# A change to a kernel

A Trainium2 kernel in raw Bass. Each change is traced through the code before it is run; then its result is given, and at the end why.

## The inputs

The reference program's inputs, by name, type and shape:

~~~text
x: float32 [8, 1024, 512]
ctx_1024: float32 [8, 1024, 512]
g_xattn: float32 [1]
g_ffn: float32 [1]
L0_xattn_w_q: float32 [512, 512]
L0_xattn_w_k: float32 [512, 512]
L0_xattn_w_v: float32 [512, 512]
L0_ffn_W1: float32 [2048, 512]
L0_ffn_b1: float32 [2048]
L0_ffn_W2: float32 [512, 2048]
L0_ffn_b2: float32 [512]
~~~

## The kernel

This version passes the check below. Parts that the changes do not touch are left out, as marked.

~~~python
from contextlib import ExitStack
import math
import concourse.bass as bass
from concourse import mybir
ALU = mybir.AluOpType
ACT = mybir.ActivationFunctionType
AX = mybir.AxisListType
F32 = mybir.dt.float32
F16 = mybir.dt.float16
I32 = mybir.dt.int32
RMAX = bass.bass_isa.ReduceOp.max
RADD = bass.bass_isa.ReduceOp.add
P = 128
HI, LO = 0, 1
PASSES = ((HI, HI), (LO, HI), (HI, LO))
def gated_block(nc, x, ctxT, g_xattn, g_ffn, wqT, wkT, wv, w1T, b1c, w2T, b2, out):
    B, _, DC, S = ctxT.shape
    N, D = x.shape
    FC = b1c.shape[1]
    NT = N // P
    TB = S // P
    BODY = 2 * TB
    TURNS = NT // BODY
    GT = 4
    NG = NT // GT
    EPS = 1e-5
    NEG = -3.0e38
    XN = 2.0 ** 10
    TOP = 2.0 ** 13
    T_DOWN = 2.0 ** -18
    V_DOWN = 2.0 ** -22
    P_UP = 2.0 ** 14
    G_TOP = 2.0 ** 14
    TINY = 2.0 ** -40
    x_tiles = x.rearrange("(t p) d -> t p d", p=P)
    out_tiles = out.rearrange("(t p) d -> t p d", p=P)
    es = ExitStack()
    with es:
        def sb(name, shape, dt=F32):
            return es.enter_context(nc.sbuf_tensor(name, shape, dt))
        def ps(name, shape, dt=F32):
            return es.enter_context(nc.psum_tensor(name, shape, dt))
        def sem(name):
            return es.enter_context(nc.semaphore(name))
# ... lines 45 to 49 left out
        v_s = sb("v_s", [P, 2, 2, TB, D], F16)
        xnT = sb("xnT", [P, 2, 2, DC, 2 * P], F16)
        x_ring = sb("x_ring", [P, 8, D])
        xn32 = sb("xn32", [P, 2, D])
        xn_s = sb("xn_s", [P, 2, 2, D], F16)
        p32 = sb("p32", [P, S])
        p_s = sb("p_s", [P, 2, S], F16)
        pT = sb("pT", [P, 2, S], F16)
        x2_ring = sb("x2_ring", [P, 4, D])
        w1_s = sb("w1_s", [P, DC, FC * P], F16)
        w2_s = sb("w2_s", [P, FC, D], F16)
        WR = 3
        WCH = 1024
        w_in = sb("w_in", [P, WR, WCH])
        g32 = sb("g32", [P, 2, 4 * P])
        w_neg = g32[:, 1].bitcast(F16)
        b2_row = sb("b2_row", [P, D])
        b1_s = sb("b1_s", [P, FC])
        ident = sb("ident", [P, P], F16)
        causal = sb("causal", [P, P])
        bn6 = sb("bn6", [P, 2, 6])
        mv = sb("mv", [P, 2, 2])
        var_s = sb("var_s", [P, 2])
        rstd = sb("rstd", [P, 2])
        minus_half = sb("minus_half", [P, 1])
# ... lines 75 to 78 left out
        osc = sb("osc", [P, 2])
# ... lines 80 to 93 left out
        yT = ctx_s[:, 0, :, :, :].rearrange("p a c s -> p (a c s)") \
            .rearrange("p (g a c n) -> p g a c n", g=2, a=2, c=DC)
        v_old = v_s[:, 0, :, :, :].rearrange("p a t d -> p (a t d)")
        g_s = v_old[:, 0:4 * 2 * 512].rearrange("p (r a n) -> p r a n", r=4, a=2)
        y_out = v_old[:, 4096:8192].bitcast(F32).rearrange("p (t d) -> p t d", d=D)
        s_ps = ps("s_ps", [P, S])
        pT_ps = ps("pT_ps", [P, 2, S], F16)
        v_ps = ps("v_ps", [P, D])
        t_ps = ps("t_ps", [P, 2, 2 * P])
        o_ps = ps("o_ps", [P, D])
        pT32 = pT_ps[:, :, :].rearrange("p a n -> p (a n)").bitcast(F32)
        a_ps = y_ps = [s_ps[:, 0:D], s_ps[:, D:2 * D], pT32[:, 0:D], pT32[:, D:2 * D]]
        h_ps = [v_ps[:, :], t_ps[:, :, :].rearrange("p a n -> p (a n)")]
        x_in = [sem(f"x_in{i}") for i in range(8)]
        ctx_in = sem("ctx_in")
        w_qk_in = [sem(f"w_qk_in{c}") for c in range(DC)]
        w_v_in, small_in = sem("w_v_in"), sem("small_in")
        consts = sem("consts")
# ... lines 112 to 121 left out
        x_turned = [sem(f"x_turned{i}") for i in range(2)]
        turn_issued, turn_free = sem("turn_issued"), sem("turn_free")
        t_mm, t_hi, t_split = sem("t_mm"), sem("t_hi"), sem("t_split")
        v_mm, v_hi, v_split = sem("v_mm"), sem("v_hi"), sem("v_split")
        s_mm, s_masked, s_max, s_bias = sem("s_mm"), sem("s_masked"), sem("s_max"), sem("s_bias")
        p_exp, p_hi, p_split = sem("p_exp"), sem("p_hi"), sem("p_split")
        p_tr, pT_ready = sem("p_tr"), sem("pT_ready")
        pv_mm, o_inv, o_scaled, o_done = sem("pv_mm"), sem("o_inv"), sem("o_scaled"), sem("o_done")
        x2_stored = [sem(f"x2_stored{i}") for i in range(4)]
        w_loaded = [sem(f"w_loaded{i}") for i in range(WR)]
        w_summed, w_total, w_total_all, w_thresh = sem("w_summed"), sem("w_total"), sem("w_total_all"), sem("w_thresh")
        w_negs, w_ternary = sem("w_negs"), sem("w_ternary")
        x2_loaded = [sem(f"x2_loaded{i}") for i in range(8)]
        x2_biased = sem("x2_biased")
        h_mm, g_act, g_hi, g_split = sem("h_mm"), sem("g_act"), sem("g_hi"), sem("g_split")
# ... lines 137 to 140 left out
        def col(c, n=1):
            return sc[:, c:c + n]
        C_ALLW, C_AMAX = C_ALLA + 2, C_ALLA + 4
        PRODUCTS = {-5: (0, 1), -4: (2,), -3: (3,)}
        A_SLOT, C_SLOT = -3, -2
        ctx_batches = ctxT
        LN_LEAD, XT_LEAD, T_LEAD = 5, 4, 2
        FIRST_SLOT = -LN_LEAD
        W_PLAN = {NT - 15: "SSS", NT - 14: "SSS", NT - 13: "SSS", NT - 12: "SS", NT - 11: "TS", NT - 10: "TS",
                  NT - 9: "TS", NT - 8: "TS", NT - 7: "TS", NT - 6: "TT", NT - 5: "TT", NT - 4: "TT", NT - 3: "TT",
                  NT - 2: "TT", NT - 1: "T"}
        TOTAL_SLOTS = {NT - 12: 0, NT - 6: 1}
        FIRST_SPLITS = {-2: (0,), -1: (1, 2), 0: (3,)}
        CTX_SPLITS = {5: (0,), 6: (1, 2), 7: (3,)}
        def ctx_step(s):
            return s % TB
        W_CHUNKS = [(src, dst, k) for src, dst in ((w1T, w1_s), (w2T, w2_s)) for k in range(DC * FC * P // WCH)]
        NW = len(W_CHUNKS)
        W_STEPS = []
        for at, kinds in W_PLAN.items():
            for kind in kinds:
                W_STEPS.append((at, kind, sum(k == kind for _, k, _ in W_STEPS)))
        def w_turn(t, kind):
            return [(m, n) for m, (at, k, n) in enumerate(W_STEPS) if at == t and k == kind]
        def w_dst(n):
            _, dst, k = W_CHUNKS[n]
            return dst[:, :, :].rearrange("p a n -> p (a n)")[:, k * WCH:(k + 1) * WCH]
        def turned_before(it, s):
            return it * BODY * 16 + 16 * ((s + LN_LEAD) - (s + LN_LEAD) % 2)
        LN_STEPS = (2, 4, 7, 10)
        block = es.enter_context(nc.Block())
        @block.sync
        def _(sp):
            def load_x(tile):
                sp.dma_start(x_ring[:, tile], x_tiles[tile]).then_inc(x_in[tile], 16)
            load_x(0)
            for c in range(DC):
                sp.dma_start(wqk_in[:, 0, c], wqT[:, c]).then_inc(w_qk_in[c], 16)
                sp.dma_start(wqk_in[:, 1, c], wkT[:, c]).then_inc(w_qk_in[c], 16)
                if c < 2:
                    load_x(c + 1)
            sp.dma_start(wv32, wv).then_inc(w_v_in, 16)
            sp.dma_start(raw[:, :], ctx_batches[0].rearrange("p c s -> p (c s)")).then_inc(ctx_in, 16)
            for t in range(3, 8):
                load_x(t)
            def load_ctx(batch):
                sp.wait_ge(ctx_split, 4 * batch)
                sp.dma_start(raw[:, :], ctx_batches[batch].rearrange("p c s -> p (c s)")).then_inc(ctx_in, 16)
            def load_weights(m):
                if m >= WR:
                    _, kind, n = W_STEPS[m - WR]
                    sp.wait_ge(w_summed if kind == "S" else w_ternary, n + 1)
                src, _, k = W_CHUNKS[W_STEPS[m][2]]
                sp.dma_start(w_in[:, m % WR], src[:, k * WCH:(k + 1) * WCH]).then_inc(w_loaded[m % WR], 16)
            def load_x2(tile, u):
                sp.dma_start(x2_in[:, u], out_tiles[tile]).then_inc(x2_loaded[u], 16)
            def turn(k, r, dst):
                sp.wait_ge(xn_lo, k + 1)
                sp.sem_inc(turn_issued, 1)
                for a in (HI, LO):
                    sp.dma_start_transpose(dst[:, a], xn_s[:, r, a]).then_inc(x_turned[r], 16)
            def turn_row(it, s, last=False):
                t = it * BODY + s
                k = t + XT_LEAD
                if last and k >= NT:
                    turn(k, s % 2, yT[:, 0, :, :, (k - NT) * P:(k - NT + 1) * P])
                    return
                if s + XT_LEAD >= 4:
                    sp.wait_ge(t_mm, k - 2)
                    sp.sem_inc(turn_free, 1)
                pr, q = ((s + XT_LEAD) // 2) % 2, (s + XT_LEAD) % 2
                turn(k, s % 2, xnT[:, pr, :, :, q * P:(q + 1) * P])
            def slot(it, s, last=False):
                t = it * BODY + s
                if not last or t + XT_LEAD < NT + GT:
                    turn_row(it, s, last)
                if last:
                    for m, (at, _, _) in enumerate(W_STEPS):
                        if at == t:
                            load_weights(m)
                if not last or t + 7 < NT:
                    sp.wait_ge(o_done, t)
                    sp.dma_start(x_ring[:, (s + 7) % 8], x_tiles[t + 7]).then_inc(x_in[(s + 7) % 8], 16)
                sp.wait_ge(o_done, t)
                sp.dma_start(out_tiles[t - 1], x2_ring[:, (s - 1) % 4]).then_inc(x2_stored[(s - 1) % 4], 16)
                if s % TB == 7 and (not last or t + 9 < NT):
                    load_ctx(it * 2 + s // TB + 2)
            for i in range(4):
                sp.sem_inc(x2_stored[i], 16)
                sp.sem_inc(y_stored[i], 16)
            sp.sem_inc(y_done, GT)
            for s in range(-XT_LEAD, 1):
                turn_row(0, s)
            load_ctx(1)
            with sp.Fori(0, TURNS - 1) as it:
                for s in range(1, BODY + 1):
                    slot(it, s)
            for s in range(1, BODY + 1):
                slot(TURNS - 1, s, last=True)
                if s == BODY - 6:
                    sp.wait_ge(ctx_split, 4 * B)
                    for i in range(4):
                        sp.wait_ge(x2_stored[i], 2 * 16)
                        load_x2(i, i)
            for i in range(4):
                sp.wait_ge(x2_stored[i], 16 * (NT // 4 + 1))
            def group(it, gg, last=False):
                g = it * 2 + gg
                if not last or g + 1 < NG:
                    sp.wait_ge(y_done, (g + 1) * GT)
                    for i in range(GT):
                        load_x2(g * GT + GT + i, ((gg + 1) % 2) * GT + i)
                    sp.wait_ge(h_mm, g * FC + 1)
                    sp.sem_inc(turn_free, 1)
                    for i in range(GT):
                        turn(NT + GT + g * GT + i, i % 2, yT[:, (gg + 1) % 2, :, :, i * P:(i + 1) * P])
                for i in range(GT):
                    sp.wait_ge(y_done, (g + 1) * GT + i + 1)
                    sp.dma_start(out_tiles[g * GT + i], y_out[:, i]).then_inc(y_stored[i], 16)
            with sp.Fori(0, NG // 2 - 1) as it:
                group(it, 0)
                group(it, 1)
            group(NG // 2 - 1, 0, last=True)
            group(NG // 2 - 1, 1, last=True)
            for i in range(4):
                sp.wait_ge(y_stored[i], 16 * (NG + 1))
        @block.gpsimd
        def _(pool):
            g = nc.gpsimd
            g.memset(ident[:, :], 0.0).then_inc(consts, 1)
            g.memset(causal[:, :], 0.0).then_inc(consts, 1)
            g.memset(minus_half[:, :], -0.5).then_inc(consts, 1)
            pool.wait_ge(consts, 3)
            g.affine_select(out=ident[:, :], in_=ident[:, :], compare_op=ALU.not_equal, fill=1.0, base=0,
                            pattern=[[-1, P]], channel_multiplier=1).then_inc(consts, 1)
            g.affine_select(out=causal[:, :], in_=causal[:, :], compare_op=ALU.is_ge, fill=NEG, base=0,
                            pattern=[[-1, P]], channel_multiplier=1).then_inc(consts, 1)
            pool.wait_ge(small_in, 64)
            def norm(it, s, ctx_batch=None):
                k = it * BODY + s + LN_LEAD
                r = (s + LN_LEAD) % 2
                pool.wait_ge(ln_var, k + 1)
                g.tensor_tensor(rstd[:, r:r + 1], var_s[:, r:r + 1], minus_half[:, :], ALU.pow).then_inc(ln_rstd, 1)
                pool.wait_ge(xn_hi, k + 1)
                if ctx_batch is not None:
                    pool.wait_ge(ctx_max, ctx_batch + 1)
                if s + LN_LEAD >= 2:
                    pool.wait_ge(x_turned[r], turned_before(it, s))
                g.tensor_tensor(xn_s[:, r, LO], xn32[:, r], xn_s[:, r, HI], ALU.subtract).then_inc(xn_lo, 1)
            def slot(it, s, last=False):
                t = it * BODY + s
                reduce_ctx = s > 0 and ctx_step(s) == 3 and (not last or t + TB < NT)
                if not last or t + LN_LEAD < NT + GT:
                    norm(it, s, it * 2 + s // TB + 1 if reduce_ctx else None)
                if last and t + LN_LEAD >= NT and t + LN_LEAD < NT + GT:
                    add_bias(t + LN_LEAD - NT, t + LN_LEAD - NT)
                if reduce_ctx:
                    g.partition_all_reduce(call[:, :], cmax[:, :], P, RMAX).then_inc(ctx_max_all, 1)
                if last and t in TOTAL_SLOTS:
                    w = TOTAL_SLOTS[t]
                    pool.wait_ge(w_total, w + 1)
                    g.partition_all_reduce(wtot[:, 2 + w:3 + w], wtot[:, w:w + 1], P, RADD).then_inc(w_total_all, 1)
            def add_bias(tile, u):
                pool.wait_ge(xn_ready, NT + tile + 1)
                g.tensor_tensor(x2_in[:, u], x2_in[:, u], b2_row[:, :], ALU.add).then_inc(x2_biased, 1)
            for s in range(FIRST_SLOT, 1):
# ... lines 307 to 322 left out
            def group(it, gg):
                for i in range(GT):
                    tile = it * 2 * GT + gg * GT + GT + i
                    r = i % 2
                    pool.wait_ge(ln_var, NT + tile + 1)
                    g.tensor_tensor(rstd[:, r:r + 1], var_s[:, r:r + 1], minus_half[:, :], ALU.pow).then_inc(ln_rstd, 1)
                    pool.wait_ge(xn_hi, NT + tile + 1)
                    pool.wait_ge(x_turned[r], 16 * (NT + tile - i % 2))
                    g.tensor_tensor(xn_s[:, r, LO], xn32[:, r], xn_s[:, r, HI], ALU.subtract).then_inc(xn_lo, 1)
                    add_bias(tile, ((gg + 1) % 2) * GT + i)
            with pool.Fori(0, NG // 2 - 1) as it:
# ... lines 334 to 337 left out
        def _(act):
            a = nc.scalar
            act.dma_start(col(C_G0), g_xattn.partition_broadcast(P)).then_inc(small_in, 16)
            act.dma_start(col(C_G1), g_ffn.partition_broadcast(P)).then_inc(small_in, 16)
            act.dma_start(b1_s[:, :], b1c).then_inc(small_in, 16)
            act.dma_start(b2_row[:, :], b2.partition_broadcast(P)).then_inc(small_in, 16)
            act.wait_ge(small_in, 64)
            a.activation(col(C_TANH0, 2), col(C_G0, 2), ACT.Tanh).then_inc(tanh_done, 1)
            raw4 = raw[:, :].rearrange("p (c s) -> p c s", c=DC)
            def ctx_upper(batch, par, q):
                act.wait_ge(ctx_scaled, batch + 1)
                cols = slice(q * 2 * P, (q + 1) * 2 * P)
                a.activation(ctx_s[:, par, HI, :, cols], raw4[:, :, cols], ACT.Copy,
                             scale=csc[:, :]).then_inc(ctx_hi, 1)
            def softmax(it, s):
                t = it * BODY + s
                w = (s % TB + 1) * P
                r = s % 2
                act.wait_ge(s_bias, t + 1)
                act.wait_ge(p_split, t)
                a.activation(p32[:, 0:w], s_ps[:, 0:w], ACT.Exp, bias=ebias[:, r:r + 1],
                             scale=esc[:, (s // TB) % 2:(s // TB) % 2 + 1],
                             accum_out=rowsum[:, r:r + 1]).then_inc(p_exp, 1)
                act.wait_ge(p_exp, t + 1)
                act.wait_ge(p_tr, t)
                a.activation(p_s[:, HI, 0:w], p32[:, 0:w], ACT.Copy, scale=P_UP).then_inc(p_hi, 1)
            def sum_weight(m, n):
                act.wait_ge(w_loaded[m % WR], 16 * (m // WR + 1))
                a.activation(w_dst(n), w_in[:, m % WR], ACT.Abs, accum_out=wsum[:, n:n + 1]).then_inc(w_summed, 1)
            def slot(it, s, last=False):
                t = it * BODY + s
                if s >= 0 and (not last or t < NT):
                    softmax(it, s)
                if s >= -T_LEAD and (not last or t < NT - T_LEAD):
                    pr, h = ((s + T_LEAD) // 2) % 2, s % 2
                    act.wait_ge(t_mm, t + T_LEAD + 1)
                    a.activation(tT[:, pr, HI, 2 * h:2 * h + 2], t_ps[:, :, :], ACT.Copy,
                                 scale=T_DOWN).then_inc(t_hi, 1)
                if not last or t + LN_LEAD < NT + GT:
                    k = t + LN_LEAD
                    r = (s + LN_LEAD) % 2
                    act.wait_ge(xn_ready, k + 1)
                    if s + LN_LEAD >= 2:
                        act.wait_ge(x_turned[r], turned_before(it, s))
                    a.activation(xn_s[:, r, HI], xn32[:, r], ACT.Copy).then_inc(xn_hi, 1)
                if s > 0 and (not last or t + TB < NT):
                    for q in CTX_SPLITS.get(ctx_step(s), ()):
                        ctx_upper(it * 2 + s // TB + 1, (s // TB + 1) % 2, q)
                if s >= -1 and (not last or t + 1 < NT):
                    j, par = (s + 1) % TB, ((s + 1) // TB) % 2
                    act.wait_ge(v_mm, t + 2)
                    a.activation(v_s[:, par, HI, j], v_ps[:, :], ACT.Copy, scale=V_DOWN).then_inc(v_hi, 1)
                for m, n in w_turn(t, "S") if last else ():
                    sum_weight(m, n)
# ... lines 392 to 406 left out
            def hidden(F, f):
                act.wait_ge(h_mm, F + 1)
                if f >= 2:
                    act.wait_ge(g_split, F - 1)
                a.activation(g32[:, f % 2], h_ps[f % 2], ACT.Gelu, bias=b1_s[:, f % FC:f % FC + 1],
                             scale=1.0 / XN).then_inc(g_act, 1)
                act.wait_ge(g_act, F + 1)
                a.activation(g_s[:, f % 4, HI], g32[:, f % 2], ACT.Copy, scale=col(C_SG)).then_inc(g_hi, 1)
            def group(it, gg, last=False):
                for f in range(FC):
                    F = it * 2 * FC + gg * FC + f
                    if not last or F + 2 < NG * FC:
                        hidden(F + 2, f + 2)
                    if f in LN_STEPS and (not last or F + FC < NG * FC):
                        i = LN_STEPS.index(f)
                        k = NT + GT + (it * 2 + gg) * GT + i
                        act.wait_ge(xn_ready, k + 1)
                        act.wait_ge(x_turned[i % 2], 16 * (k - i % 2))
                        a.activation(xn_s[:, i % 2, HI], xn32[:, i % 2], ACT.Copy).then_inc(xn_hi, 1)
# ... lines 426 to 433 left out
        def _(dve):
            v = nc.vector
            links = [0]
            def linked(ins):
                links[0] += 1
                ins.then_inc(link, 1)
                dve.wait_ge(link, links[0])
            def power_scale(mx, pw, scale, top):
                linked(v.tensor_scalar(mx, mx, TINY, None, ALU.max))
                linked(v.tensor_scalar(pw.bitcast(I32), mx.bitcast(I32), 0x7F800000, None, ALU.bitwise_and))
                linked(v.reciprocal(scale, pw))
                linked(v.tensor_scalar(scale, scale, top, None, ALU.mult))
            raw4 = raw[:, :].rearrange("p (c s) -> p c s", c=DC)
            def ctx_lower(batch, par, q):
                dve.wait_ge(ctx_hi, 4 * batch + q + 1)
                cols = slice(q * 2 * P, (q + 1) * 2 * P)
                v.scalar_tensor_tensor(out=ctx_s[:, par, LO, :, cols], in0=raw4[:, :, cols], scalar=csc[:, :],
                                       in1=ctx_s[:, par, HI, :, cols], op0=ALU.mult,
                                       op1=ALU.subtract).then_inc(ctx_split, 1)
            def scale_wv():
# ... lines 454 to 459 left out
                power_scale(col(C_ALLW, 2), col(C_PW, 2), col(C_SW, 2), TOP)
                v.tensor_scalar(col(C_SG), col(C_SG), G_TOP / TOP, None, ALU.mult).then_inc(wv_scaled, 1)
                dve.wait_ge(tanh_done, 1)
                linked(v.tensor_scalar(col(C_FW), col(C_PW), col(C_TANH0), 1.0 / (P_UP * V_DOWN * TOP * TOP),
# ... lines 464 to 466 left out
            def wv_lower():
                dve.wait_ge(wv_hi, 1)
                v.scalar_tensor_tensor(out=wv_s[:, LO], in0=wv32, scalar=col(C_SW), in1=wv_s[:, HI],
                                       op0=ALU.mult, op1=ALU.subtract).then_inc(wv_split, 1)
            def ctx_half(h):
                return v.tensor_reduce(cmax[:, h:h + 1], raw[:, h * DC * S // 2:(h + 1) * DC * S // 2], AX.X, ALU.max,
                                       apply_absolute_value=True)
            def scale_first_ctx():
                dve.wait_ge(ctx_max_all, 1)
                linked(v.tensor_tensor(col(C_CM), call[:, 0:1], call[:, 1:2], ALU.max))
                power_scale(col(C_CM), col(C_CP), col(C_CR), TOP)
                v.tensor_copy(csc[:, :], col(C_CR)).then_inc(ctx_scaled, 1)
                dve.wait_ge(ctx_scaled, 1)
                linked(v.tensor_scalar(fsc[:, 0:1], col(C_FW), col(C_CP), None, ALU.mult))
                linked(v.tensor_scalar(esc[:, 0:1], col(C_EA), col(C_CP), None, ALU.mult))
            def scale_product():
                for n, half in enumerate((s_ps[:, :], pT32)):
                    dve.wait_ge(a_mm, n + 1)
                    ins = v.tensor_reduce(col(C_AMAX + n), half, AX.X, ALU.max, apply_absolute_value=True)
                ins.then_inc(amax, 1)
                dve.wait_ge(amax_all, 1)
                linked(v.tensor_tensor(col(C_MA), col(C_ALLA), col(C_ALLA + 1), ALU.max))
                power_scale(col(C_MA), col(C_PA), col(C_SA), TOP)
                v.tensor_scalar(col(C_EA), col(C_PA), 1.0 / (XN * T_DOWN * TOP * TOP * math.sqrt(D)), None,
                                ALU.mult).then_inc(a_scaled, 1)
                for m in range(DC):
                    dve.wait_ge(a_hi, m + 1)
                    v.scalar_tensor_tensor(out=a_s[:, LO, m], in0=a_ps[m], scalar=col(C_SA), in1=a_s[:, HI, m],
                                           op0=ALU.mult, op1=ALU.subtract).then_inc(a_split, 1)
            def ln_variance(k, r):
                v.bn_aggr(mv[:, r], bn6[:, r]).then_inc(aggr_done, 1)
                dve.wait_ge(aggr_done, k + 1)
                v.tensor_scalar(var_s[:, r:r + 1], mv[:, r, 1:2], EPS, XN ** -2, ALU.add, ALU.mult).then_inc(ln_var, 1)
            def ln_rows(k, r, src, free):
                dve.wait_ge(ln_rstd, k + 1)
                if free:
                    dve.wait_ge(xn_lo, k - 1)
                v.tensor_scalar(xn32[:, r], src, mv[:, r, 0:1], rstd[:, r:r + 1], ALU.subtract,
                                ALU.mult).then_inc(xn_ready, 1)
            def ctx_scale(batch, par, nth):
                dve.wait_ge(ctx_max_all, batch + 1)
                def after(ins, n):
                    ins.then_inc(link, 1)
                    dve.wait_ge(link, nth * 4 + links[0] + n)
# ... lines 511 to 519 left out
            def slot(it, s, last=False):
# ... lines 521 to 526 left out
                if norm:
                    if not last or k < NT:
                        src = x_ring[:, (s + LN_LEAD) % 8]
                        dve.wait_ge(x_in[(s + LN_LEAD) % 8], it * 2 * 16 + ((s + LN_LEAD) // 8 + 1) * 16)
                    else:
                        src = x2_in[:, k - NT]
                        dve.wait_ge(x2_loaded[k - NT], 16)
                if s >= 1:
                    w = ((s - 1) % TB + 1) * P
                    dve.wait_ge(p_tr, t)
                    v.tensor_copy(pT[:, :, 0:w], pT_ps[:, :, 0:w]).then_inc(pT_ready, 1)
                if norm:
                    v.bn_stats(bn6[:, rk], src).then_inc(bn_done, 1)
                if live:
                    dve.wait_ge(s_mm, t + 1)
                    diag = s_ps[:, i * P:(i + 1) * P]
                    v.tensor_tensor(diag, diag, causal[:, :], ALU.add).then_inc(s_masked, 1)
                    dve.wait_ge(s_masked, t + 1)
                    v.tensor_reduce(negmax[:, r:r + 1], s_ps[:, 0:(i + 1) * P], AX.X, ALU.max,
                                    negate=True).then_inc(s_max, 1)
                    dve.wait_ge(s_max, t + 1)
# ... lines 548 to 550 left out
                    v.tensor_scalar(ebias[:, r:r + 1], negmax[:, r:r + 1], esc[:, par:par + 1], None,
                                    ALU.mult).then_inc(s_bias, 1)
                elif norm:
                    dve.wait_ge(bn_done, k + 1)
                if norm:
                    ln_variance(k, rk)
                if live:
                    dve.wait_ge(p_hi, t + 1)
                    v.scalar_tensor_tensor(out=p_s[:, LO, 0:(i + 1) * P], in0=p32[:, 0:(i + 1) * P], scalar=P_UP,
                                           in1=p_s[:, HI, 0:(i + 1) * P], op0=ALU.mult,
                                           op1=ALU.subtract).then_inc(p_split, 1)
                if s >= -T_LEAD and (not last or t < NT - T_LEAD):
                    pr, h = ((s + T_LEAD) // 2) % 2, s % 2
                    dve.wait_ge(t_hi, t + T_LEAD + 1)
                    v.scalar_tensor_tensor(out=tT[:, pr, LO, 2 * h:2 * h + 2], in0=t_ps[:, :, :], scalar=T_DOWN,
                                           in1=tT[:, pr, HI, 2 * h:2 * h + 2], op0=ALU.mult,
# ... lines 567 to 571 left out
                if s >= 1:
                    q = (s - 1) % 2
                    v.reciprocal(rinv[:, q:q + 1], rowsum[:, q:q + 1]).then_inc(o_inv, 1)
                    dve.wait_ge(o_inv, t)
                    par = ((s - 1) // TB) % 2
                    v.tensor_scalar(osc[:, q:q + 1], rinv[:, q:q + 1], fsc[:, par:par + 1], None,
                                    ALU.mult).then_inc(o_scaled, 1)
                    dve.wait_ge(o_scaled, t)
                    dve.wait_ge(pv_mm, t)
                    dve.wait_ge(x2_stored[(s - 1) % 4], it * (BODY // 4) * 16 + ((s - 1) // 4 + 1) * 16)
                    v.scalar_tensor_tensor(out=x2_ring[:, (s - 1) % 4], in0=o_ps[:, :], scalar=osc[:, q:q + 1],
                                           in1=x_ring[:, (s - 1) % 8], op0=ALU.mult, op1=ALU.add).then_inc(o_done, 1)
                if s >= -1 and (not last or t + 1 < NT):
                    j, par = (s + 1) % TB, ((s + 1) // TB) % 2
                    dve.wait_ge(v_hi, t + 2)
                    v.scalar_tensor_tensor(out=v_s[:, par, LO, j], in0=v_ps[:, :], scalar=V_DOWN,
                                           in1=v_s[:, par, HI, j], op0=ALU.mult,
                                           op1=ALU.subtract).then_inc(v_split, 1)
                if s > 0 and (not last or t + TB < NT):
                    batch, c = it * 2 + s // TB + 1, ctx_step(s)
# ... lines 592 to 643 left out
            def hidden(F, f, bn_tile=None):
                if bn_tile is not None:
                    dve.wait_ge(bn_done, bn_tile + 1)
                dve.wait_ge(g_hi, F + 1)
                v.scalar_tensor_tensor(out=g_s[:, f % 4, LO], in0=g32[:, f % 2], scalar=col(C_SG),
                                       in1=g_s[:, f % 4, HI], op0=ALU.mult, op1=ALU.subtract).then_inc(g_split, 1)
            def group(it, gg, last=False):
                g = it * 2 + gg
                for f in range(FC):
                    F = g * FC + f
                    norm = f in LN_STEPS and (not last or F + FC < NG * FC)
                    if norm:
                        i = LN_STEPS.index(f)
                        u = ((gg + 1) % 2) * GT + i
                        k = NT + GT + g * GT + i
                        dve.wait_ge(x2_loaded[u], (it * 16 + 16) if gg == 0 else (it * 16 + 32))
                        v.bn_stats(bn6[:, i % 2], x2_in[:, u]).then_inc(bn_done, 1)
                    if not last or F + 2 < NG * FC:
                        hidden(F + 2, f + 2, k if norm else None)
                    if norm:
                        ln_variance(k, i % 2)
                        ln_rows(k, i % 2, x2_in[:, u], True)
                    if f == FC - 1:
                        for i in range(GT):
                            dve.wait_ge(y_mm, g * GT + i + 1)
                            dve.wait_ge(x2_biased, g * GT + i + 1)
                            dve.wait_ge(y_stored[i], (g + 1) * 16)
                            v.scalar_tensor_tensor(out=y_out[:, i], in0=y_ps[i], scalar=col(C_FG),
                                                   in1=x2_in[:, gg * GT + i], op0=ALU.mult,
                                                   op1=ALU.add).then_inc(y_done, 1)
# ... lines 674 to 681 left out
        def _(pe):
            mm = nc.tensor.matmul
            def product(c):
                pe.wait_ge(w_qk_in[c], 32)
                for m in range(DC):
                    last_mm = mm(a_ps[m], wqk_in[:, 0, c, m * P:(m + 1) * P], wqk_in[:, 1, c, :],
                                 start=(c == 0), stop=(c == DC - 1))
                    if c == DC - 1 and m % 2:
                        last_mm.then_inc(a_mm, 1)
            def hidden(F, f, g):
                if f % FC == 0:
                    for r in range(2):
                        pe.wait_ge(x_turned[r], 16 * (NT + (g + 1) * GT))
                if f >= 2:
                    pe.wait_ge(g_act, F - 1)
                for a in (HI, LO):
                    for c in range(DC):
                        last_mm = mm(h_ps[f % 2], w1_s[:, c, (f % FC) * P:(f % FC + 1) * P],
                                     yT[:, (f // FC) % 2, a, c, :], start=(a == HI and c == 0),
                                     stop=(a == LO and c == DC - 1))
                last_mm.then_inc(h_mm, 1)
            def slot(it, s, last=False):
                t = it * BODY + s
                i = s % TB
                if s >= 1:
                    pe.wait_ge(p_split, t)
                    for a in (HI, LO):
                        for j in range((s - 1) % TB + 1):
                            tr = nc.tensor.transpose(pT_ps[:, a, j * P:(j + 1) * P], p_s[:, a, j * P:(j + 1) * P],
                                                     ident[:, :])
                    tr.then_inc(p_tr, 1)
                if s >= 0 and (not last or t < NT):
                    par, pr, q = (s // TB) % 2, (s // 2) % 2, s % 2
                    pe.wait_ge(t_split, t - q + 2)
                    pe.wait_ge(ctx_split, it * 8 + s // TB * 4 + i // 2 + 1)
                    if s >= 1:
                        pe.wait_ge(p_exp, t)
                    w = (i + 1) * P
                    for lo in range(0, w, 512):
                        hi = min(w, lo + 512)
                        for n, (ta, ca) in enumerate(PASSES):
                            for c in range(DC):
                                last_mm = mm(s_ps[:, lo:hi], tT[:, pr, ta, c, q * P:(q + 1) * P],
                                             ctx_s[:, par, ca, c, lo:hi], start=(n == 0 and c == 0),
                                             stop=(n == 2 and c == DC - 1))
                    last_mm.then_inc(s_mm, 1)
                if s >= -T_LEAD and (not last or t < NT - T_LEAD):
                    pr, h = ((s + T_LEAD) // 2) % 2, s % 2
                    for r in range(2):
                        pe.wait_ge(x_turned[r], it * BODY * 16 + (s + T_LEAD - h + 2) * 16)
                    if s == -T_LEAD:
                        pe.wait_ge(a_hi, DC)
                    else:
                        pe.wait_ge(t_split, t + T_LEAD)
                    for dd in range(2):
                        d = 2 * h + dd
                        for n, (xa, aa) in enumerate(PASSES):
                            if s == -T_LEAD and dd == 0 and aa == LO:
                                pe.wait_ge(a_split, DC)
                            for c in range(DC):
                                last_mm = mm(t_ps[:, dd], a_s[:, aa, c, d * P:(d + 1) * P], xnT[:, pr, xa, c, :],
                                             start=(n == 0 and c == 0), stop=(n == 2 and c == DC - 1))
                    last_mm.then_inc(t_mm, 1)
                if last and t == NT:
                    pe.wait_ge(w_ternary, NW)
                    hidden(0, 0, 0)
                    hidden(1, 1, 0)
                if s >= 1:
                    pe.wait_ge(pT_ready, t)
                    pe.wait_ge(v_split, t + 1 if not last or t < NT else NT)
                    if last and t == NT:
                        pe.wait_ge(o_done, NT - 1)
                    jn, par = (s - 1) % TB, ((s - 1) // TB) % 2
                    for n, (pa, va) in enumerate(PASSES):
                        for j in range(jn + 1):
                            last_mm = mm(o_ps[:, :], pT[:, pa, j * P:(j + 1) * P], v_s[:, par, va, j],
                                         start=(n == 0 and j == 0), stop=(n == 2 and j == jn))
                    last_mm.then_inc(pv_mm, 1)
                if s >= -1 and (not last or t + 1 < NT):
                    j, par = (s + 1) % TB, ((s + 1) // TB) % 2
                    pe.wait_ge(ctx_split, it * 8 + (s + 1) // TB * 4 + j // 2 + 1)
                    if s >= 0:
                        pe.wait_ge(v_split, t + 1)
                    else:
                        pe.wait_ge(wv_split, 1)
                    for n, (ca, va) in enumerate(PASSES):
                        for c in range(DC):
                            last_mm = mm(v_ps[:, :], ctx_s[:, par, ca, c, j * P:(j + 1) * P], wv_s[:, va, c, :],
                                         start=(n == 0 and c == 0), stop=(n == 2 and c == DC - 1))
                    last_mm.then_inc(v_mm, 1)
            for s in range(FIRST_SLOT, 1):
                slot(0, s)
                for c in PRODUCTS.get(s, ()):
                    product(c)
                if s == FIRST_SLOT:
                    pe.wait_ge(consts, 5)
            with pe.Fori(0, TURNS - 1) as it:
                for s in range(1, BODY + 1):
                    slot(it, s)
            for s in range(1, BODY + 1):
                slot(TURNS - 1, s, last=True)
            def group(it, gg, last=False):
                g = it * 2 + gg
                for f in range(FC):
                    F = g * FC + f
                    if not last or F + 2 < NG * FC:
                        hidden(F + 2, gg * FC + f + 2, g + (f + 2) // FC)
                    pe.wait_ge(g_split, F + 1)
                    for i in range(GT):
                        if f == 0:
                            pe.wait_ge(y_done, g * GT + i + 1)
                        for a in (HI, LO):
                            last_mm = mm(y_ps[i], g_s[:, f % 4, a, i * P:(i + 1) * P], w2_s[:, f, :],
                                         start=(f == 0 and a == HI), stop=(f == FC - 1 and a == LO))
                        if f == FC - 1:
                            last_mm.then_inc(y_mm, 1)
            with pe.Fori(0, NG // 2 - 1) as it:
                group(it, 0)
# ... lines 800 to 802 left out
def kernel(x, ctx_1024, g_xattn, g_ffn, L0_xattn_w_q, L0_xattn_w_k, L0_xattn_w_v, L0_ffn_W1, L0_ffn_b1,
# ... lines 804 to 807 left out
    B, S, D = x.shape
    C = D // P
    def chunks(a):
        return np.ascontiguousarray(a.reshape(a.shape[0] // P, P, -1).transpose(1, 0, 2))
# ... lines 812 to 825 left out
    args = {n: nc.dram_tensor(f"in_{n}", a.shape, mybir.dt.from_np(a.dtype), kind="ExternalInput").ap()
            for n, a in arrays.items()}
    out = nc.dram_tensor("out_y", (B * S, D), F32, kind="ExternalOutput").ap()
# ... lines 829 to 832 left out
~~~

## The check

Each version is built for the chip and then run in the instruction-level simulator with its race detector on. The run must end, and the outputs must be finite and agree with the reference within bounds. A version can fail by a data race, a semaphore race, a deadlock, NaN or inf, wrong values, a read of memory that it has not written, or a refusal by the build. The simulator fills memory that was never written with NaN and refuses most reads of bytes that still belong to an earlier tile.

## Change 1, to the kernel above

~~~diff
--- before.py
+++ after.py
@@ -53,9 +53,8 @@
         xn32 = sb("xn32", [P, 2, D])
         xn_s = sb("xn_s", [P, 2, 2, D], F16)
         p32 = sb("p32", [P, S])
-        p_s = sb("p_s", [P, 2, S], F16)
-        pT = sb("pT", [P, 2, S], F16)
-        x2_ring = sb("x2_ring", [P, 4, D])
+        p_s = sb("p_s", [P, 2, 2, S], F16)
+        pT = sb("pT", [P, 2, 2, TB, P], F16)
         w1_s = sb("w1_s", [P, DC, FC * P], F16)
         w2_s = sb("w2_s", [P, FC, D], F16)
         WR = 3
@@ -65,7 +64,6 @@
         w_neg = g32[:, 1].bitcast(F16)
         b2_row = sb("b2_row", [P, D])
         b1_s = sb("b1_s", [P, FC])
-        ident = sb("ident", [P, P], F16)
         causal = sb("causal", [P, P])
         bn6 = sb("bn6", [P, 2, 6])
         mv = sb("mv", [P, 2, 2])
@@ -97,12 +95,11 @@
         g_s = v_old[:, 0:4 * 2 * 512].rearrange("p (r a n) -> p r a n", r=4, a=2)
         y_out = v_old[:, 4096:8192].bitcast(F32).rearrange("p (t d) -> p t d", d=D)
         s_ps = ps("s_ps", [P, S])
-        pT_ps = ps("pT_ps", [P, 2, S], F16)
+        e_ps = ps("e_ps", [P, S])
         v_ps = ps("v_ps", [P, D])
         t_ps = ps("t_ps", [P, 2, 2 * P])
         o_ps = ps("o_ps", [P, D])
-        pT32 = pT_ps[:, :, :].rearrange("p a n -> p (a n)").bitcast(F32)
-        a_ps = y_ps = [s_ps[:, 0:D], s_ps[:, D:2 * D], pT32[:, 0:D], pT32[:, D:2 * D]]
+        a_ps = y_ps = [s_ps[:, 0:D], s_ps[:, D:2 * D], e_ps[:, 0:D], e_ps[:, D:2 * D]]
         h_ps = [v_ps[:, :], t_ps[:, :, :].rearrange("p a n -> p (a n)")]
         x_in = [sem(f"x_in{i}") for i in range(8)]
         ctx_in = sem("ctx_in")
@@ -125,9 +122,10 @@
         v_mm, v_hi, v_split = sem("v_mm"), sem("v_hi"), sem("v_split")
         s_mm, s_masked, s_max, s_bias = sem("s_mm"), sem("s_masked"), sem("s_max"), sem("s_bias")
         p_exp, p_hi, p_split = sem("p_exp"), sem("p_hi"), sem("p_split")
-        p_tr, pT_ready = sem("p_tr"), sem("pT_ready")
+        p_turned = [sem(f"p_turned{i}") for i in range(2)]
+        p_turn_issued = sem("p_turn_issued")
         pv_mm, o_inv, o_scaled, o_done = sem("pv_mm"), sem("o_inv"), sem("o_scaled"), sem("o_done")
-        x2_stored = [sem(f"x2_stored{i}") for i in range(4)]
+        x2_stored = [sem(f"x2_stored{i}") for i in range(8)]
         w_loaded = [sem(f"w_loaded{i}") for i in range(WR)]
         w_summed, w_total, w_total_all, w_thresh = sem("w_summed"), sem("w_total"), sem("w_total_all"), sem("w_thresh")
         w_negs, w_ternary = sem("w_negs"), sem("w_ternary")
@@ -165,6 +163,9 @@
         def w_dst(n):
             _, dst, k = W_CHUNKS[n]
             return dst[:, :, :].rearrange("p a n -> p (a n)")[:, k * WCH:(k + 1) * WCH]
+        PV0 = 2
+        def p_turned_by(it, s):
+            return it * (BODY // 2) * 32 + (s // 2 + 2) * 32
         def turned_before(it, s):
             return it * BODY * 16 + 16 * ((s + LN_LEAD) - (s + LN_LEAD) % 2)
         LN_STEPS = (2, 4, 7, 10)
@@ -181,7 +182,7 @@
                     load_x(c + 1)
             sp.dma_start(wv32, wv).then_inc(w_v_in, 16)
             sp.dma_start(raw[:, :], ctx_batches[0].rearrange("p c s -> p (c s)")).then_inc(ctx_in, 16)
-            for t in range(3, 8):
+            for t in range(3, 7):
                 load_x(t)
             def load_ctx(batch):
                 sp.wait_ge(ctx_split, 4 * batch)
@@ -210,27 +211,42 @@
                     sp.sem_inc(turn_free, 1)
                 pr, q = ((s + XT_LEAD) // 2) % 2, (s + XT_LEAD) % 2
                 turn(k, s % 2, xnT[:, pr, :, :, q * P:(q + 1) * P])
+            def turn_p(it, s):
+                r, w = s % 2, s % TB + 1
+                sp.wait_ge(p_split, it * BODY + s + 1)
+                sp.sem_inc(p_turn_issued, 1)
+                sp.wait_ge(pv_mm, it * BODY + s - 1 + PV0)
+                sp.sem_inc(p_turn_issued, 1)
+                for a in (HI, LO):
+                    sp.dma_start_transpose(pT[:, r, a, 0:w], p_s[:, r, a, 0:w * P]).then_inc(p_turned[r], 16)
             def slot(it, s, last=False):
                 t = it * BODY + s
                 if not last or t + XT_LEAD < NT + GT:
                     turn_row(it, s, last)
+                if not last or t + 6 < NT:
+                    sp.wait_ge(x2_stored[(s + 6) % 8], it * (BODY // 8) * 16 + ((s - 2) // 8 + 2) * 16)
+                    sp.dma_start(x_ring[:, (s + 6) % 8], x_tiles[t + 6]).then_inc(x_in[(s + 6) % 8], 16)
+                if not last or t < NT:
+                    turn_p(it, s)
                 if last:
                     for m, (at, _, _) in enumerate(W_STEPS):
                         if at == t:
                             load_weights(m)
-                if not last or t + 7 < NT:
-                    sp.wait_ge(o_done, t)
-                    sp.dma_start(x_ring[:, (s + 7) % 8], x_tiles[t + 7]).then_inc(x_in[(s + 7) % 8], 16)
                 sp.wait_ge(o_done, t)
-                sp.dma_start(out_tiles[t - 1], x2_ring[:, (s - 1) % 4]).then_inc(x2_stored[(s - 1) % 4], 16)
+                sp.dma_start(out_tiles[t - 1], x_ring[:, (s - 1) % 8]).then_inc(x2_stored[(s - 1) % 8], 16)
                 if s % TB == 7 and (not last or t + 9 < NT):
                     load_ctx(it * 2 + s // TB + 2)
+            for i in range(8):
+                sp.sem_inc(x2_stored[i], 16)
             for i in range(4):
-                sp.sem_inc(x2_stored[i], 16)
                 sp.sem_inc(y_stored[i], 16)
+            for r in range(2):
+                sp.sem_inc(p_turned[r], 32)
+            sp.sem_inc(pv_mm, PV0)
             sp.sem_inc(y_done, GT)
             for s in range(-XT_LEAD, 1):
                 turn_row(0, s)
+            turn_p(0, 0)
             load_ctx(1)
             with sp.Fori(0, TURNS - 1) as it:
                 for s in range(1, BODY + 1):
@@ -242,8 +258,8 @@
                     for i in range(4):
                         sp.wait_ge(x2_stored[i], 2 * 16)
                         load_x2(i, i)
-            for i in range(4):
-                sp.wait_ge(x2_stored[i], 16 * (NT // 4 + 1))
+            for i in range(8):
+                sp.wait_ge(x2_stored[i], 16 * (NT // 8 + 1))
             def group(it, gg, last=False):
                 g = it * 2 + gg
                 if not last or g + 1 < NG:
@@ -267,12 +283,9 @@
         @block.gpsimd
         def _(pool):
             g = nc.gpsimd
-            g.memset(ident[:, :], 0.0).then_inc(consts, 1)
             g.memset(causal[:, :], 0.0).then_inc(consts, 1)
             g.memset(minus_half[:, :], -0.5).then_inc(consts, 1)
-            pool.wait_ge(consts, 3)
-            g.affine_select(out=ident[:, :], in_=ident[:, :], compare_op=ALU.not_equal, fill=1.0, base=0,
-                            pattern=[[-1, P]], channel_multiplier=1).then_inc(consts, 1)
+            pool.wait_ge(consts, 2)
             g.affine_select(out=causal[:, :], in_=causal[:, :], compare_op=ALU.is_ge, fill=NEG, base=0,
                             pattern=[[-1, P]], channel_multiplier=1).then_inc(consts, 1)
             pool.wait_ge(small_in, 64)
@@ -359,8 +372,8 @@
                              scale=esc[:, (s // TB) % 2:(s // TB) % 2 + 1],
                              accum_out=rowsum[:, r:r + 1]).then_inc(p_exp, 1)
                 act.wait_ge(p_exp, t + 1)
-                act.wait_ge(p_tr, t)
-                a.activation(p_s[:, HI, 0:w], p32[:, 0:w], ACT.Copy, scale=P_UP).then_inc(p_hi, 1)
+                act.wait_ge(p_turned[r], p_turned_by(it, s) - 32)
+                a.activation(p_s[:, r, HI, 0:w], p32[:, 0:w], ACT.Copy, scale=P_UP).then_inc(p_hi, 1)
             def sum_weight(m, n):
                 act.wait_ge(w_loaded[m % WR], 16 * (m // WR + 1))
                 a.activation(w_dst(n), w_in[:, m % WR], ACT.Abs, accum_out=wsum[:, n:n + 1]).then_inc(w_summed, 1)
@@ -480,7 +493,7 @@
                 linked(v.tensor_scalar(fsc[:, 0:1], col(C_FW), col(C_CP), None, ALU.mult))
                 linked(v.tensor_scalar(esc[:, 0:1], col(C_EA), col(C_CP), None, ALU.mult))
             def scale_product():
-                for n, half in enumerate((s_ps[:, :], pT32)):
+                for n, half in enumerate((s_ps[:, :], e_ps[:, :])):
                     dve.wait_ge(a_mm, n + 1)
                     ins = v.tensor_reduce(col(C_AMAX + n), half, AX.X, ALU.max, apply_absolute_value=True)
                 ins.then_inc(amax, 1)
@@ -531,13 +544,11 @@
                     else:
                         src = x2_in[:, k - NT]
                         dve.wait_ge(x2_loaded[k - NT], 16)
-                if s >= 1:
-                    w = ((s - 1) % TB + 1) * P
-                    dve.wait_ge(p_tr, t)
-                    v.tensor_copy(pT[:, :, 0:w], pT_ps[:, :, 0:w]).then_inc(pT_ready, 1)
                 if norm:
                     v.bn_stats(bn6[:, rk], src).then_inc(bn_done, 1)
                 if live:
+                    if s == 0:
+                        dve.wait_ge(consts, 3)
                     dve.wait_ge(s_mm, t + 1)
                     diag = s_ps[:, i * P:(i + 1) * P]
                     v.tensor_tensor(diag, diag, causal[:, :], ALU.add).then_inc(s_masked, 1)
@@ -556,8 +567,8 @@
                     ln_variance(k, rk)
                 if live:
                     dve.wait_ge(p_hi, t + 1)
-                    v.scalar_tensor_tensor(out=p_s[:, LO, 0:(i + 1) * P], in0=p32[:, 0:(i + 1) * P], scalar=P_UP,
-                                           in1=p_s[:, HI, 0:(i + 1) * P], op0=ALU.mult,
+                    v.scalar_tensor_tensor(out=p_s[:, r, LO, 0:(i + 1) * P], in0=p32[:, 0:(i + 1) * P], scalar=P_UP,
+                                           in1=p_s[:, r, HI, 0:(i + 1) * P], op0=ALU.mult,
                                            op1=ALU.subtract).then_inc(p_split, 1)
                 if s >= -T_LEAD and (not last or t < NT - T_LEAD):
                     pr, h = ((s + T_LEAD) // 2) % 2, s % 2
@@ -577,9 +588,8 @@
                     v.tensor_scalar(osc[:, q:q + 1], rinv[:, q:q + 1], fsc[:, par:par + 1], None,
                                     ALU.mult).then_inc(o_scaled, 1)
                     dve.wait_ge(o_scaled, t)
-                    dve.wait_ge(pv_mm, t)
-                    dve.wait_ge(x2_stored[(s - 1) % 4], it * (BODY // 4) * 16 + ((s - 1) // 4 + 1) * 16)
-                    v.scalar_tensor_tensor(out=x2_ring[:, (s - 1) % 4], in0=o_ps[:, :], scalar=osc[:, q:q + 1],
+                    dve.wait_ge(pv_mm, t + PV0)
+                    v.scalar_tensor_tensor(out=x_ring[:, (s - 1) % 8], in0=o_ps[:, :], scalar=osc[:, q:q + 1],
                                            in1=x_ring[:, (s - 1) % 8], op0=ALU.mult, op1=ALU.add).then_inc(o_done, 1)
                 if s >= -1 and (not last or t + 1 < NT):
                     j, par = (s + 1) % TB, ((s + 1) // TB) % 2
@@ -703,13 +713,6 @@
             def slot(it, s, last=False):
                 t = it * BODY + s
                 i = s % TB
-                if s >= 1:
-                    pe.wait_ge(p_split, t)
-                    for a in (HI, LO):
-                        for j in range((s - 1) % TB + 1):
-                            tr = nc.tensor.transpose(pT_ps[:, a, j * P:(j + 1) * P], p_s[:, a, j * P:(j + 1) * P],
-                                                     ident[:, :])
-                    tr.then_inc(p_tr, 1)
                 if s >= 0 and (not last or t < NT):
                     par, pr, q = (s // TB) % 2, (s // 2) % 2, s % 2
                     pe.wait_ge(t_split, t - q + 2)
@@ -746,17 +749,6 @@
                     pe.wait_ge(w_ternary, NW)
                     hidden(0, 0, 0)
                     hidden(1, 1, 0)
-                if s >= 1:
-                    pe.wait_ge(pT_ready, t)
-                    pe.wait_ge(v_split, t + 1 if not last or t < NT else NT)
-                    if last and t == NT:
-                        pe.wait_ge(o_done, NT - 1)
-                    jn, par = (s - 1) % TB, ((s - 1) // TB) % 2
-                    for n, (pa, va) in enumerate(PASSES):
-                        for j in range(jn + 1):
-                            last_mm = mm(o_ps[:, :], pT[:, pa, j * P:(j + 1) * P], v_s[:, par, va, j],
-                                         start=(n == 0 and j == 0), stop=(n == 2 and j == jn))
-                    last_mm.then_inc(pv_mm, 1)
                 if s >= -1 and (not last or t + 1 < NT):
                     j, par = (s + 1) % TB, ((s + 1) // TB) % 2
                     pe.wait_ge(ctx_split, it * 8 + (s + 1) // TB * 4 + j // 2 + 1)
@@ -769,12 +761,21 @@
                             last_mm = mm(v_ps[:, :], ctx_s[:, par, ca, c, j * P:(j + 1) * P], wv_s[:, va, c, :],
                                          start=(n == 0 and c == 0), stop=(n == 2 and c == DC - 1))
                     last_mm.then_inc(v_mm, 1)
+                if s >= 1:
+                    pe.wait_ge(p_turned[(s - 1) % 2], p_turned_by(it, s - 1))
+                    pe.wait_ge(v_split, t)
+                    if last and t == NT:
+                        pe.wait_ge(o_done, NT - 1)
+                    jn, par = (s - 1) % TB, ((s - 1) // TB) % 2
+                    for n, (pa, va) in enumerate(PASSES):
+                        for j in range(jn + 1):
+                            last_mm = mm(o_ps[:, :], pT[:, (s - 1) % 2, pa, j], v_s[:, par, va, j],
+                                         start=(n == 0 and j == 0), stop=(n == 2 and j == jn))
+                    last_mm.then_inc(pv_mm, 1)
             for s in range(FIRST_SLOT, 1):
                 slot(0, s)
                 for c in PRODUCTS.get(s, ()):
                     product(c)
-                if s == FIRST_SLOT:
-                    pe.wait_ge(consts, 5)
             with pe.Fori(0, TURNS - 1) as it:
                 for s in range(1, BODY + 1):
                     slot(it, s)
~~~

### Trace

1. Hunks in order.
- SBUF: `p_s` and `pT` gain a two-slot dimension, and `x2_ring` and `ident` go.
- PSUM: `pT_ps` becomes `e_ps` [P, S] F32, used in `a_ps`/`y_ps`.
- Semaphores: `p_tr` and `pT_ready` go, `p_turned[2]` and `p_turn_issued` come, and `x2_stored` grows to 8.
- Helpers: `PV0 = 2` and `p_turned_by`.
- Sync: first x loads stop at tile 6. New `turn_p`, x load of t+6, x2 stored from `x_ring`, seeds, `turn_p(0, 0)`, final waits over 8.
- Pool: ident code goes, and the memset wait is `consts` 2.
- Scalar: `p_s[:, r, HI]` waits on `p_turned[r]`.
- Vector: reduction of `e_ps`, copy of `pT_ps` removed, `consts` 3 wait at s = 0, `p_s[:, r, LO]`, `pv_mm` at t + PV0, and x2 into `x_ring` with no `x2_stored` wait.
- Tensor: transposes and their `p_split` wait go. PV moves after V, and its waits are `p_turned` and `v_split` t. The `consts` 5 wait goes.

2. Space. `p_s` grows 4096 to 8192 bytes, `pT` likewise, `x2_ring` frees 4·512·4 = 8192 and `ident` 256, so SBUF shrinks by 256 bytes. PSUM banks: `s_ps` 2, `e_ps` 2, `v_ps` 1, `t_ps` 1, `o_ps` 1, seven of eight.

3. Is the x ring safe at reuse? TB = 8 and BODY = 16. Slot s loads tile t+6 into (s-2)%8 after `x2_stored` reaches `it*32 + ((s-2)//8+2)*16`. s = 1: slot 7, value 16, the seed; nothing lives there. s = 2: slot 0, value 32, seed plus the store of tile 0. s = 16: slot 6, 48, seed plus tiles 6 and 14. Turn 1, s = 1: 32+16 = 48, tiles 7 and 15. Each store follows `sp.wait_ge(o_done, t)`, and the vector reads of that x precede `o_done` on one in-order queue. The final value 16·(NT/8+1) counts NT/8 stores, and `load_x2(i, i)` at 32 means tile i is stored. Closed.

4. Are the new transposes legal? The Trainium skill's page on DMA asks for HWDGE, an SBUF destination, 2-byte data and partitions in multiples of 16. They issue from sync, are F16, 128 partitions, SBUF to SBUF. Every transpose issues from that queue, so the two-stream hazard does not arise. The destination [P, w, P] has the form of `xnT[...][:, a]`.

5. `p_turned` counts. Seed 32 and 32 per tile of that parity. PV of tile 0: `p_turned_by(0, 0)` = 64. Tile 2: 96. Tile 15: (7+2)·32 = 288 = seed plus eight tiles. The scalar engine rewrites `p_s[:, r]` at 32 less, so tile t-2 has been fully turned. The next pair on that semaphore depends on `p_split`, which follows that wait, so two tiles never mix on one semaphore.

6. `pT` reuse. `turn_p` waits `pv_mm` for t-1+2. At t = 2 that is 3, the seed plus PV of tile 0, the last reader of `pT[:, 0]`. At t = 0 and 1 the seed meets it. The seed comes from sync before its first `turn_p`, and tensor's first increment needs that turn, so the mix on `pv_mm` is ordered.

7. Does a queue lock up? At slot t sync needs `p_split` t+1 (vector slot t) and PV of tile t-2 (tensor slot t-1). Tensor at slot t needs the turn of tile t-1. All point backwards. `load_weights` now follows `turn_p`; `sum_weight` ends the scalar slot, after `p_hi`. The place of the ternary work in the vector slot is left out. No printed cycle.

8. Constants. Two memsets and one `affine_select` make 3, and vector waits for 3 at s = 0 before adding `causal`. Later slots follow on the same queue.

9. What did tensor's removed `p_split` wait also order? `s_ps` is protected by `p_exp` t. For `v_ps` in `hidden(0, 0, 0)` at t = NT, the last read gives `v_split` NT. Sync loads the last weight chunk only after `turn_p(NT-1)` and `p_split` NT, which follows that read; tensor waits `w_ternary` NW, which needs that chunk. Closed.

10. What stops PV from overwriting `o_ps` while vector still reads the previous tile? PV in tensor slot t writes tile t-1. Vector reads tile t-2 in its slot t-1, giving `o_done` t-1. The old line waited `v_split` t+1, raised in vector slot t-1 after that read. The new line is `pe.wait_ge(v_split, t)`, raised in vector slot t-2, before it.

11. For middle slots, say t = 10, V now stands before PV and itself waits `v_split` t+1 = 11, raised after the `o_done` 10 increment was issued on the vector queue before it and its read started earlier. By the in-order queue this keeps the old cover. At t = NT the explicit `pe.wait_ge(o_done, NT - 1)` does so.

12. At t = NT-1, V is skipped by `not last or t + 1 < NT`, and the `o_done` line applies only at `t == NT`. The required point is `o_done` NT-2, in vector slot NT-2. Tensor's waits in slot NT-1 are:
- `t_split` NT: vector slot NT-3.
- `ctx_split`: the context splits, not this read.
- `p_exp` NT-1: scalar, needing `s_bias` from vector slot NT-2, before the read.
- T matmuls: skipped.
- `v_split` NT-1: vector slot NT-3.
- `p_turned` of tile NT-2: sync needed `p_split` NT-1, again earlier in vector slot NT-2, and `pv_mm` NT-1+... 

13. Correction of the last count: t = NT-2 gives `pv_mm` NT-3+2, so PV of tile NT-4 is complete, which says nothing about vector's read of tile NT-3. Sync waits `o_done` NT-2 only after that `turn_p`; its last earlier one is NT-3. No chain reaches the read of `o_ps` for tile NT-3, so tensor's write for tile NT-2 is unordered against it, in the same bank and partitions. The Trainium skill's page on PSUM calls such an overlap a collision.

14. Forecast. Ring counts, transposes and seeds hold. The uncovered access is the PV of tile NT-2 against vector's read of `o_ps` for tile NT-3. The DMA latency of the turn may keep them apart in time, but no semaphore does, so the race detector is expected to report a data race on `o_ps` near the end of attention.

Verdict before the run: it fails with a data race (chance of passing: 17 in 100).

### Result

The version failed with a data race.

~~~text
PsumBankConflict: PSUM bank conflict (core 0): DVE READ(o_ps) and the earlier PE WRITE(o_ps) both use PSUM bank 6, partitions 0-31, and nothing orders them: the earlier instruction is PE instruction #4305 and engine DVE is only synchronized with PE instructions through #4267.
Prior Instruction I-6821 :  PE Matmult out=[dt.float32@o_ps_set:[[512, 128], [1, 512]]] in=[dt.float16@v_s_set+11264:[[16384, 128], [1, 512]], dt.float16@pT_set+1792:[[4096, 128], [1, 128]]] start_tensor_calc=False stop_tensor_calc=False tile_size=(128, 128) tile_position=(0, 0) 
Current Instruction I-3784 : DVE TensorScalarPtr wait:S[pv_mm]>=64 out=[dt.float32@x_ring_set+2560:[[4096, 128], [1, 512]]] in=[dt.float32@o_ps_set:[[512, 128], [1, 512]], dt.float32@osc_set+1:[[2, 128], [1, 1]], dt.float32@x_ring_set+2560:[[4096, 128], [1, 512]]] op0=AluOpType.mult reverse0=False op1=AluOpType.add reverse1=False apply_transpose=False is_tensor_scalar_addr=False is_scalar_tensor_tensor=True is_tensor_tensor_scan=False negate_second_output=False  update:S[o_done]++1
~~~

## Trying a fix

Steps 12 to 14 found this fault. The vector read waiting `pv_mm` 64 is t = 62, tile 61; `pT_set+1792` and `v_s_set+11264` are block 6 of tile 62's PV. A repair must order tensor slot NT-1 after `o_done` NT-2.

~~~diff
--- before.py
+++ after.py
@@ -765,6 +765,6 @@
                     pe.wait_ge(p_turned[(s - 1) % 2], p_turned_by(it, s - 1))
                     pe.wait_ge(v_split, t)
-                    if last and t == NT:
-                        pe.wait_ge(o_done, NT - 1)
+                    if last and t >= NT - 1:
+                        pe.wait_ge(o_done, t - 1)
                     jn, par = (s - 1) % TB, ((s - 1) // TB) % 2
                     for n, (pa, va) in enumerate(PASSES):
~~~

In slot NT-1 tensor now waits `o_done` NT-2, raised by the read of tile NT-3; slot NT keeps its wait for NT-1. That read needs only the PV issued in tensor slot NT-2, so no cycle appears, and the next `o_done` increment follows the wait through `pv_mm`. Earlier slots keep the cover of V's `v_split` wait. The remaining risk is a second fault in the feed-forward phase or in left-out lines. Chance of passing: 88 in 100.

The patched version passed the check.

The run confirms that nothing else in the check fails once tensor slot 63 waits `o_done` 62; the patched version was not run on a chip. The patch cures the fault: the wait names the read itself, and only the unsafe overlap goes. The try's "needs only the PV issued in tensor slot NT-2" is false: Vector also waits there for `s_mm` 63 and `p_hi` 63, neither needing tensor slot 63.

## Why change 1 failed

The passing kernel covered `o_ps` in slot NT-1 twice: by `pT_ready` t, raised in vector slot t after the earlier slot's read, and by PV's own `v_split` t + 1. The change removed the first and lowered the second.

Deciding rule: TensorE and VectorE may not use one bank and quadrant unordered (the Trainium skill's page on PSUM, and the message). A chip would be exposed too: to `PSUM_COLLISION` and wrong data if the accesses overlap, and to wrong values without any overlap if the PV of tile NT-2 writes `o_ps` before Vector has read tile NT-3; not run.

The trace in hindsight. The forecast was right, by the real cause. Steps 10, 12 and 13 decided it, and they hold once step 13 has replaced the unfinished `pv_mm` count at the end of step 12.

Step 11 is wrong where it says that `v_split` 11 is "raised after the `o_done` 10 increment was issued": `v_split` 11 comes from vector slot 9, after `o_done` 9. That is still the value needed for t = 10, so its conclusion stands.

Step 9 asked what the removed `p_split` wait ordered, but no step asked it of the removed `pT_ready`, which also guarded `o_ps`. The patched version settles for the simulator the doubts on transposes, ring counts and deadlock (steps 3 to 7), the left-out place of the ternary work in step 7 included.

To carry over. When a change removes or lowers a wait before a PSUM write, find which remaining wait proves the previous reader finished, and recount it in the last slots, where conditional blocks and the waits inside them are skipped.
